# A change to a kernel

A Trainium2 kernel in Tile for eight cores. Each change is traced through the code before it is run; then its result is given, and at the end why.

## The inputs

From the reference program:

~~~python
kernel_name = 'mk_seq_postln_d1_jaxref_r4_c9e7ab'
_drawn_inputs = setup_float32
def setup_float32(seed: int=0):
    np.random.seed(seed)
    _w = jnp.asarray
    def _L0_attn_setup():
        import jax, jax.numpy as jnp
        import numpy as np
        B, T, D_MODEL, D_STATE = (8, 512, 256, 64)
        key = jax.random.key(0)
        ks = jax.random.split(key, 11)
        def lecun(k, shape):
            fan_in = shape[0]
            return jax.random.normal(k, shape, jnp.float32) / jnp.sqrt(jnp.float32(fan_in))
        return {'x': jax.random.normal(ks[0], (B, T, D_MODEL), jnp.float32), 'W_in': lecun(ks[1], (D_MODEL, D_STATE)), 'b_in': jnp.zeros((D_STATE,), jnp.float32), 'W_gate': lecun(ks[2], (D_MODEL, D_MODEL)), 'b_gate': jnp.zeros((D_MODEL,), jnp.float32), 'A': lecun(ks[3], (D_STATE, D_STATE)), 'Bm': lecun(ks[4], (D_STATE, D_STATE)), 'C': lecun(ks[5], (D_MODEL, D_STATE)), 'D': lecun(ks[6], (D_MODEL, D_STATE)), 'W_out': lecun(ks[7], (D_MODEL, D_MODEL)), 'b_out': jnp.zeros((D_MODEL,), jnp.float32)}
    _L0_attn_in = _L0_attn_setup()
    def _L0_ffn_setup():
        import jax, jax.numpy as jnp
        import numpy as np
        def _binarize(w):
            alpha = jax.lax.stop_gradient(jnp.mean(jnp.abs(w), axis=1, keepdims=True))
            bw = alpha * jnp.sign(w)
            return w + jax.lax.stop_gradient(bw - w)
        key = jax.random.key(0)
        k1, k2, k3, k4, k5 = jax.random.split(key, 5)
        D, H = (256, 1024)
        x = jax.random.normal(k1, (64, 196, D), dtype=jnp.float32)
        w1 = jax.random.normal(k2, (H, D), dtype=jnp.float32) * 0.02
        b1 = jax.random.normal(k3, (H,), dtype=jnp.float32) * 0.02
        w2 = jax.random.normal(k4, (D, H), dtype=jnp.float32) * 0.02
        b2 = jax.random.normal(k5, (D,), dtype=jnp.float32) * 0.02
        return {'x': x, 'w1': w1, 'b1': b1, 'w2': w2, 'b2': b2}
    _L0_ffn_in = _L0_ffn_setup()
    _d = {'L0_attn_x': _L0_attn_in['x'], 'L0_attn_W_in': _L0_attn_in['W_in'], 'L0_attn_b_in': _L0_attn_in['b_in'], 'L0_attn_W_gate': _L0_attn_in['W_gate'], 'L0_attn_b_gate': _L0_attn_in['b_gate'], 'L0_attn_A': _L0_attn_in['A'], 'L0_attn_Bm': _L0_attn_in['Bm'], 'L0_attn_C': _L0_attn_in['C'], 'L0_attn_D': _L0_attn_in['D'], 'L0_attn_W_out': _L0_attn_in['W_out'], 'L0_attn_b_out': _L0_attn_in['b_out'], 'L0_ffn_w1': _L0_ffn_in['w1'], 'L0_ffn_b1': _L0_ffn_in['b1'], 'L0_ffn_w2': _L0_ffn_in['w2'], 'L0_ffn_b2': _L0_ffn_in['b2']}
    _x0 = _d['L0_attn_x']
    _d['L0_attn_x'] = jax.random.normal(jax.random.fold_in(jax.random.key(0), 1), (2, 4096, 256), dtype=_x0.dtype)
    del _x0
    return _d
def setup_float32(seed=0):
    import zlib
    import numpy as np
    out = dict(_drawn_inputs(seed))
    spreads = {'L0_attn_b_in': (0.0, 0.52), 'L0_attn_b_gate': (0.0, 0.727), 'L0_attn_b_out': (0.0, 0.1)}
    factors = {'L0_ffn_b1': 8.0, 'L0_ffn_b2': 2.923}
    for name, (base, spread) in spreads.items():
        noise = np.random.default_rng([zlib.crc32(name.encode()), seed]).standard_normal(out[name].shape)
        drawn = base * np.exp(spread * noise) if base else spread * noise
        out[name] = jnp.asarray(drawn.astype(out[name].dtype))
    for name, factor in factors.items():
        out[name] = (out[name] * factor).astype(out[name].dtype)
    return out
def setup_inputs():
    return {k: jnp.asarray(v).astype(jnp.bfloat16) for k, v in setup_float32(0).items()}
~~~

## The kernel

This version passes the check below.

~~~python
import ml_dtypes
import numpy as np
import concourse.bass as bass
import concourse.tile as tile
from concourse import mybir
from concourse.libnrt import PhysicalAddress, logical_to_physical_core_id
from concourse.masks import make_identity
from concourse.replica_groups import get_dma_mask_from_physical
BF = mybir.dt.bfloat16
F16 = mybir.dt.float16
F32 = mybir.dt.float32
AF = mybir.ActivationFunctionType
OP = mybir.AluOpType
AX = mybir.AxisListType
NT = 1024
L = 8
C = 128
HC = 3
WARM = 18
HALF = 64
UC = HALF + HC
EPS = 1e-5
TOL = 2.0 ** -7
BIG = 3e38
NDUMMY = 4
PIECES = ((0, 2), (2, 4), (4, 5), (5, 6), (6, 7), (7, 8))
def input_shard_spec():
    return {}
def kernel(tc, ins, outs):
    nc = tc.nc
    x = ins["L0_attn_x"]
    xf = x[:, :, :].rearrange("b t d -> (b t) d")
    of = outs[0][:, :, :].rearrange("b t d -> (b t) d")
    pid = nc.sync.partition_id()
    live = np.ones(8, np.float32)
    live[[0, 4]] = 0.0
    mtab = nc.inline_tensor(np.repeat(live[:, None], 64, 1))
    hal = HC * L
    ht = np.zeros((8, hal, hal + L * UC), np.float32)
    ht[:, :, 0:hal] = live[:, None, None] * np.eye(hal)
    mr = np.ones((8, 2, L, UC), np.float32)
    mr[:, 0, :, 0:HC] = live[:, None, None]
    ht[:, 0:2, hal:] = mr.reshape(8, 2, L * UC)
    htab = nc.inline_tensor(ht.astype(ml_dtypes.bfloat16))
    ftab = nc.inline_tensor(-np.eye(8, 1, dtype=np.float32))
    with tc.sbuf_pool(name="k", bufs=1) as kp, tc.psum_pool(name="ps", bufs=1) as pp, \
            tc.sbuf_pool(name="wk", bufs=4) as wk, tc.manual_schedule():
        body(tc, nc, ins, xf, of, pid, ftab, mtab, htab, kp, pp, wk)
def body(tc, nc, ins, xf, of, pid, ftab, mtab, htab, kp, pp, wk):
    def rows(nme):
        return ins[nme][:, :].rearrange("(k p) s -> p k s", p=128)
    def sb(shape, name, dt=BF):
        return kp.tile(shape, dt, name=name)
    win = sb([128, 2, 64], "win")
    w1 = sb([128, 8, 256], "w1")
    bm = sb([64, 64], "bm")
    am = sb([64, 64], "am")
    nc.scalar.dma_start(out=win[:], in_=rows("L0_attn_W_in"))
    nc.scalar.dma_start(out=bm[:], in_=ins["L0_attn_Bm"][:, :])
    nc.scalar.dma_start(out=am[:], in_=ins["L0_attn_A"][:, :])
    hm_t = sb([HC * L, HC * L + L * UC], "hm_t")
    pid_a = nc.scalar.partition_id()
    nc.scalar.dma_start(out=hm_t[:], in_=htab[bass.ds(pid_a, 1), :, :].rearrange("o p q -> (o p) q"))
    hd = hm_t[:, 0:HC * L]
    mrow = hm_t[0:2, HC * L:].rearrange("p (j c) -> p j c", j=L)
    ident = sb([128, 128], "ident")
    make_identity(nc, ident[:])
    bsel = sb([128, 2], "bsel")
    nc.gpsimd.memset(bsel[:], 0.0)
    for hf in range(2):
        nc.gpsimd.dma_start(out=bsel[hf * 64:hf * 64 + 64, hf:hf + 1], in_=ins["L0_attn_b_in"][:].unsqueeze(1))
    mask = sb([64, 1], "mask", F32)
    xs = sb([128, L, 256], "xs")
    xh = sb([HC * L, 256], "xh")
    xsrc = xf[bass.ds(pid * NT, NT), :].rearrange("(p j) d -> p j d", p=128)
    hbase = ((pid + 7) % 8) * NT + (NT - HC * L)
    nc.sync.dma_start(out=xs[:, 6:8, :], in_=xsrc[:, 6:8, :])
    nc.sync.dma_start(out=xh[:], in_=xf[bass.ds(hbase, HC * L), :])
    nc.sync.dma_start(out=xs[:, 0:3, :], in_=xsrc[:, 0:3, :])
    nc.sync.dma_start(out=xs[:, 3:6, :], in_=xsrc[:, 3:6, :])
    wg = sb([128, 2, 256], "wg")
    cdr = sb([128, 2, 2, 64], "cdr")
    wo = sb([128, 2, 256], "wo")
    w2 = sb([128, 2, 1024], "w2")
    nc.sync.dma_start(out=mask[:], in_=mtab[bass.ds(pid, 1), :].rearrange("o p -> p o"))
    nc.sync.dma_start(out=w1[:], in_=rows("L0_ffn_w1"))
    nc.sync.dma_start(out=w2[:], in_=rows("L0_ffn_w2"))
    nc.sync.dma_start(out=wo[:], in_=rows("L0_attn_W_out"))
    first = sb([1, 1], "first", F32)
    nc.sync.dma_start(out=first[:], in_=ftab[bass.ds(pid, 1), :])
    brow = sb([10, 128], "brow")
    bb = sb([128, 512], "bb")
    nc.gpsimd.dma_start(out=brow[0:2, :], in_=ins["L0_attn_b_gate"][:].rearrange("(k p) -> k p", p=128))
    nc.gpsimd.dma_start(out=brow[2:10, :], in_=ins["L0_ffn_b1"][:].rearrange("(k p) -> k p", p=128))
    nc.gpsimd.dma_start(out=bb[:, 0:256], in_=ins["L0_attn_b_out"][:].unsqueeze(0).broadcast_to([128, 256]))
    nc.gpsimd.dma_start(out=bb[:, 256:512], in_=ins["L0_ffn_b2"][:].unsqueeze(0).broadcast_to([128, 256]))
    scr = sb([128, 512], "scr")
    nc.vector.memset(scr[:], 0.0)
    tiny = sb([128, 8], "tiny", F32)
    nc.scalar.activation(tiny[:, 0:1], scr[:, 0:1], AF.Gelu)
    nc.scalar.dma_start(out=wg[:], in_=rows("L0_attn_W_gate"))
    nc.scalar.dma_start(out=cdr[:, 0, :, :], in_=rows("L0_attn_C"))
    nc.scalar.dma_start(out=cdr[:, 1, :, :], in_=rows("L0_attn_D"))
    bd = sb([128, 2, 128], "bd")
    nc.vector.memset(bd[:], 0.0)
    wbz = sb([128, 2, 2, 128], "wbz")
    nc.vector.memset(wbz[:], 0.0)
    cdz = sb([128, 2, 2, 256], "cdz")
    winz = sb([128, 2, 2, 128], "winz")
    nc.vector.memset(winz[:], 0.0)
    ident2 = sb([128, 128], "ident2")
    nc.gpsimd.tensor_scalar(ident2[:], ident[:], 2.0, None, OP.mult)
    dd = sb([128, 16], "dd", F32)
    nc.vector.memset(dd[:], 0.0)
    swp = sb([128, 128], "swp", F16)
    nc.gpsimd.tensor_copy(swp[:, 0:64], ident[:, 64:128])
    nc.gpsimd.tensor_copy(swp[:, 64:128], ident[:, 0:64])
    mhalf = sb([128, 2], "mhalf", F32)
    nc.vector.memset(mhalf[:], -0.5)
    nc.gpsimd.memset(cdz[:], 0.0)
    warm = pp.tile([128, 512], F32, name="warm", tag="P3")
    def dummy(n):
        for _ in range(n):
            nc.tensor.matmul(warm[:], scr[:, 0:128], scr[:], start=True, stop=True)
    dummy(NDUMMY)
    winT = sb([64, 2, 128], "winT")
    pw = pp.tile([64, 2, 128], BF, name="pwin", tag="a0")
    for k in range(2):
        nc.tensor.transpose(pw[:, k, :], win[:, k, :], ident[:])
    nc.vector.tensor_copy(winT[:], pw[:])
    dummy(1)
    pwb = pp.tile([128, 2, 64], F32, name="pwb", tag="a1")
    for k in range(2):
        nc.tensor.matmul(pwb[:, k, :], winT[:, k, :], bm[:], start=(k == 0), stop=(k == 1), skip_group_check=True)
    for hf in range(2):
        nc.vector.tensor_copy(bd[hf * 64:hf * 64 + 64, 0, hf * 64:hf * 64 + 64], bm[:])
    dummy(1)
    brb = sb([2, 128], "brb")
    pbb = pp.tile([2, 128], F32, name="pbb", tag="P0")
    nc.tensor.matmul(pbb[:], bsel[:], bd[:, 0, :], start=True, stop=True)
    for hf in range(2):
        nc.vector.tensor_copy(wbz[:, hf, :, hf * 64:hf * 64 + 64], pwb[:])
    nc.vector.tensor_copy(brb[:], pbb[:])
    dummy(1)
    bi32 = sb([128, 1], "bi32", F32)
    for hf in range(2):
        nc.gpsimd.tensor_copy(bd[hf * 64:hf * 64 + 64, 1, hf * 64:hf * 64 + 64], am[:])
    for hf in range(2):
        nc.gpsimd.tensor_copy(winz[:, hf, :, hf * 64:hf * 64 + 64], win[:])
        nc.gpsimd.tensor_copy(bi32[hf * 64:hf * 64 + 64, :], bsel[hf * 64:hf * 64 + 64, hf:hf + 1])
    xT = sb([128, 2, L, C + HC], "xT")
    us = sb([128, L, UC], "us")
    hx = {}
    def xtr_pe(a, b):
        hx[a] = pp.tile([128, 2, b - a, 128], BF, name="ptx", tag={6: "a0", 0: "a1", 3: "P1"}[a])
        for k in range(2):
            for j in range(a, b):
                nc.tensor.transpose(hx[a][:, k, j - a, :], xs[:, j, k * 128:(k + 1) * 128], ident[:])
    def xtr_ev(a, b):
        nc.vector.tensor_copy(xT[:, :, a:b, HC:], hx[a][:])
    def umm(a, b, tag):
        pu = pp.tile([128, b - a, UC], F32, name="pu", tag=tag)
        for k in range(2):
            for hf in range(2):
                nc.tensor.matmul(pu[:], winz[:, hf, k, :], xT[:, k, a:b, hf * HALF:hf * HALF + UC],
                                 start=(k == 0 and hf == 0), stop=(k == 1 and hf == 1))
        nc.vector.tensor_scalar(us[:, a:b, :], pu[:], bi32[:], None, OP.add)
    def umask(a, b):
        nc.vector.tensor_scalar(us[0:64, a:b, 0:HC], us[0:64, a:b, 0:HC], mask[0:64, :], None, OP.mult)
    hw = [sb([128, L, HALF], f"h{q}", F16) for q in range(HC + 1)]
    hm = hw[HC]
    pvs = [None] * (HC + 1)
    START = HC * L - WARM
    def vdir(q, a, b, first):
        if first:
            pvs[q] = pp.tile([128, L, HALF], F32, name="pv", tag=f"v{q % 2}")
        o = pvs[q][:, a:b, :]
        for k in range(2):
            for hf in range(2):
                c0 = hf * HALF + q
                nc.tensor.matmul(o, wbz[:, hf, k, :], xT[:, k, a:b, c0:c0 + HALF], start=(first and k == 0 and hf == 0), stop=False, skip_group_check=True)
        nc.tensor.matmul(o, brb[:], mrow[:, a:b, q:q + HALF], start=False, stop=False, skip_group_check=True)
    def vmm(q, a, b, first):
        if first:
            pvs[q] = pp.tile([128, L, HALF], F32, name="pv", tag=f"v{q % 2}")
        nc.tensor.matmul(pvs[q][:, a:b, :], bd[:, 0, :], us[:, a:b, q:q + HALF], start=first, stop=False, skip_group_check=True)
    def step(s, pre=()):
        q, j = s // L, s % L
        if s > START:
            prev = hw[(s - 1) // L][:, (s - 1) % L, :]
            nc.tensor.matmul(pvs[q][:, j, :], bd[:, 1, :], prev, start=False, stop=(j == L - 1), skip_group_check=True)
        for f in pre:
            f()
        nc.scalar.activation(hw[q][:, j, :], pvs[q][:, j, :], AF.Tanh)
    b32 = sb([128, 10], "b32", F32)
    cd = sb([128, 2, 2, 2, 64], "cd")
    woh = sb([128, 2, 256], "woh")
    tg = sb([128, 2, L, C], "tg")
    qx = sb([128, 2, L, C], "qx")
    x2b = sb([128, L, 256], "x2b")
    sw1T = sb([128, 2, 1024], "sw1T")
    bw2T = sb([128, 8, 256], "bw2T")
    junk = sb([128, 256], "junk")
    s1 = sb([128, 8, 256], "s1")
    s2 = sb([128, 2, 1024], "s2")
    a1 = sb([128, 8], "a1", F32)
    a2 = sb([128, 2, 4], "a2", F32)
    a2s = sb([128, 2], "a2s", F32)
    bbh = sb([128, 256], "bbh")
    Ps = [None] * 4
    def kw(tag):
        d = pp.tile([128, 512], F32, name="kw", tag=tag)
        nc.tensor.matmul(d[:], scr[:, 0:128], scr[:], start=True, stop=True)
    def f_bias():
        pbt = pp.tile([128, 10], BF, name="pbt", tag="a0")
        nc.tensor.transpose(pbt[:], brow[:], ident[0:10, 0:10])
        nc.vector.tensor_scalar(b32[:, 0:2], pbt[:, 0:2], 0.5, None, OP.mult)
        nc.vector.tensor_copy(b32[:, 2:10], pbt[:, 2:10])
    def f_cdup():
        for dup in range(2):
            nc.gpsimd.tensor_copy(cd[:, :, :, dup, :], cdr[:])
    def f_cd():
        pc = pp.tile([128, 2, 256], BF, name="pc", tag="a1")
        for i in range(2):
            for m in range(2):
                nc.tensor.transpose(pc[:, i, m * 128:m * 128 + 128], cd[:, i, m, :, :].rearrange("p a s -> p (a s)"), ident[:])
        for hf in range(2):
            nc.vector.tensor_copy(cdz[hf * 64:hf * 64 + 64, :, hf, :], pc[hf * 64:hf * 64 + 64, :, :])
    gt = {}
    def f_gate(g, m, k, tag):
        gs = slice(g * 4, g * 4 + 4)
        if k == 0:
            gt[g, m] = pp.tile([128, 4, C], F32, name="pg", tag=tag)
        nc.tensor.matmul(gt[g, m][:], wg[:, k, m * 128:m * 128 + 128], xT[:, k, gs, HC:], start=(k == 0), stop=(k == 1))
    def f_gact(g, m, h):
        js = slice(g * 4 + h * 2, g * 4 + h * 2 + 2)
        nc.scalar.activation(tg[:, m, js, :], gt[g, m][:, h * 2:h * 2 + 2, :], AF.Tanh, bias=b32[:, m:m + 1], scale=0.5)
    tm = sb([128, 2, L, C], "tm")
    def f_qx(g, m):
        gs = slice(g * 4, g * 4 + 4)
        nc.vector.tensor_scalar(tm[:, m, gs, :], tg[:, m, gs, :], -1.0, None, OP.add)
        nc.gpsimd.tensor_tensor(qx[:, m, gs, :], tm[:, m, gs, :], xT[:, m, gs, HC:], OP.mult)
    def f_x2b(j):
        nc.gpsimd.tensor_tensor(x2b[:, j, :], xs[:, j, :], bbh[:], OP.add)
    def f_woh():
        nc.vector.tensor_scalar(woh[:], wo[:], 0.5, None, OP.mult)
    def f_P(p):
        Ps[p] = pp.tile([128, 2, 2, 128], F32, name="P", tag=f"P{p}")
        for m in range(2):
            for hf in range(2):
                nc.tensor.matmul(Ps[p][:, m, :, hf * 64:hf * 64 + 64], cdz[:, 1, hf, m * 128:m * 128 + 128],
                                 us[:, 2 * p:2 * p + 2, HC:], start=(m == 0 and hf == 0), stop=False, skip_group_check=True)
    def f_sgn(dst, src):
        nc.vector.tensor_scalar(dst, src, BIG, 1.0, OP.mult, OP.min)
    def f_abs1s(t):
        nc.scalar.activation(junk[:], w1[:, t, :], AF.Abs, scale=1.0 / 256, accum_out=a1[:, t:t + 1])
    def f_abs2(k, t):
        nc.scalar.activation(junk[:], w2[:, k, t * 256:t * 256 + 256], AF.Abs, scale=1.0 / 1024, accum_out=a2[:, k, t:t + 1])
    def f_abs2v(t):
        nc.vector.tensor_reduce(a2[:, 1, t:t + 1], w2[:, 1, t * 256:t * 256 + 256], AX.X, OP.add, apply_absolute_value=True)
    def f_a2(k):
        nc.vector.tensor_reduce(a2s[:, k:k + 1], a2[:, k, :], AX.X, OP.add)
        if k == 1:
            nc.vector.tensor_scalar(a2s[:, 1:2], a2s[:, 1:2], 1.0 / 1024, None, OP.mult)
    def f_scale2(k):
        nc.vector.tensor_scalar(s2[:, k, :], s2[:, k, :], -1.0, a2s[:, k:k + 1], OP.max, OP.mult)
    def f_w1T(k, hh, tag):
        pw = pp.tile([128, 4, 128], BF, name="pw", tag=tag)
        for t in range(4):
            nc.tensor.transpose(pw[:, t, :], s1[:, hh * 4 + t, k * 128:k * 128 + 128], ident[:])
        nc.vector.tensor_scalar(sw1T[:, k, hh * 512:hh * 512 + 512].rearrange("p (t f) -> p t f", t=4), pw[:], -1.0, None, OP.max)
    def f_w2T(k, hh, tag, ev=nc.vector.tensor_copy):
        pw = pp.tile([128, 4, 128], BF, name="pw", tag=tag)
        for t in range(4):
            nc.tensor.transpose(pw[:, t, :], s2[:, k, (hh * 4 + t) * 128:(hh * 4 + t) * 128 + 128], ident[:])
        ev(bw2T[:, hh * 4:hh * 4 + 4, k * 128:k * 128 + 128], pw[:])
    def f_bb():
        nc.vector.tensor_scalar(bbh[:], bb[:, 0:256], 0.5, None, OP.mult)
    fill = {s: [] for s in range(START, (HC + 1) * L)}
    def at(s, f, *a):
        fill[START + s].append(lambda: f(*a))
    at(0, vdir, 1, 6, 8, True)
    at(0, xtr_pe, 3, 6)
    at(0, xtr_ev, 3, 6)
    at(1, vdir, 1, 0, 3, False)
    at(1, f_sgn, s1[:], w1[:])
    at(2, vdir, 1, 3, 6, False)
    at(2, f_bias)
    at(2, f_bb)
    at(2, f_cdup)
    at(3, umm, 3, 6, "P0")
    at(3, umask, 3, 6)
    at(4, umm, 6, 8, "P3")
    at(4, f_gate, 0, 0, 0, "P1")
    at(5, f_gate, 0, 0, 1, "P1")
    at(5, umm, 0, 3, "P0")
    at(5, umask, 0, 3)
    at(5, umask, 6, 8)
    at(6, f_gate, 0, 1, 0, "P2")
    at(6, f_w1T, 0, 0, "a0")
    at(7, f_gate, 0, 1, 1, "P2")
    at(7, vmm, 2, 0, 8, True)
    at(8, f_cd)
    at(8, f_gate, 1, 0, 0, "P1")
    at(9, f_gate, 1, 0, 1, "P1")
    at(9, f_w1T, 1, 0, "a0")
    at(9, f_sgn, s2[:], w2[:])
    at(10, f_gate, 1, 1, 0, "P2")
    at(10, f_P, 0)
    at(10, f_qx, 0, 0)
    at(10, f_qx, 0, 1)
    at(11, f_gate, 1, 1, 1, "P2")
    for j in range(4):
        at(10 + j // 2, f_abs2v, j)
    at(12, f_w1T, 0, 1, "a0")
    at(12, f_a2, 1)
    at(12, f_P, 3)
    at(12, f_qx, 1, 0)
    at(13, f_w1T, 1, 1, "a1")
    at(13, f_scale2, 1)
    at(14, f_P, 1)
    at(14, f_qx, 1, 1)
    at(14, f_woh)
    at(15, vmm, 3, 0, 8, True)
    at(15, f_P, 2)
    at(16, f_w2T, 1, 0, "a0")
    at(17, f_w2T, 1, 1, "a1")
    for t, s in enumerate((3, 4, 5)):
        at(s, f_abs1s, t)
    gl = [(0, 0, 6), (0, 1, 8), (1, 0, 10), (1, 1, 12)]
    for g, m, s in gl:
        at(s, f_gact, g, m, 0)
        at(s + 1, f_gact, g, m, 1)
    for t in range(4):
        at(14 + t, f_abs2, 0, t)
    for j in range(8):
        at((3, 4, 5, 6, 11, 11, 14, 14)[j], f_x2b, j)
    x1 = sb([128, L, 256], "x1")
    x1b = sb([128, L, 256], "x1b")
    x1T = sb([128, 2, L, 128], "x1T")
    evs = [sb([128, 8, (b - a) * 256 + (4 if a == 0 else 0)], f"ev{a}") for a, b in PIECES]
    nc.gpsimd.memset(evs[0][:, :, 2 * 256:], 0.0)
    T = {}
    def stats(srcs):
        n = len(srcs)
        st = wk.tile([128, 2, 6], F32, name="st")
        mv = wk.tile([128, 2, 2], F32, name="mv")
        rs = wk.tile([128, 2], F32, name="rs")
        for i in range(n):
            nc.vector.bn_stats(st[:, i, :], srcs[i])
        for i in range(n):
            nc.vector.bn_aggr(mv[:, i, :], st[:, i, :])
        nc.vector.tensor_scalar(rs[:, 0:n], mv[:, 0:n, 1], EPS, None, OP.add)
        nc.gpsimd.tensor_tensor(rs[:, 0:n], rs[:, 0:n], mhalf[:, 0:n], OP.pow)
        return mv, rs
    def negb(mv, rs, n):
        nb = wk.tile([128, 2], F32, name="nb")
        nc.vector.scalar_tensor_tensor(nb[:, 0:n], mv[:, 0:n, 0], -1.0, rs[:, 0:n], OP.mult, OP.mult)
        return nb
    def norms(dsts, srcs, mv, rs, eng, nb=None):
        n = len(srcs)
        if eng is nc.scalar and nb is None:
            nb = negb(mv, rs, n)
        for i in range(n):
            if eng is nc.vector:
                nc.vector.tensor_scalar(dsts[i], srcs[i], mv[:, i, 0:1], rs[:, i:i + 1], OP.subtract, OP.mult)
            else:
                nc.scalar.activation(dsts[i], srcs[i], AF.Identity, bias=nb[:, i:i + 1], scale=rs[:, i:i + 1])
    def S1(p):
        j = 2 * p
        for m in range(2):
            for hf in range(2):
                nc.tensor.matmul(Ps[p][:, m, :, hf * 64:hf * 64 + 64], cdz[:, 0, hf, m * 128:m * 128 + 128],
                                 hm[:, j:j + 2, :], start=False, stop=(m == 1 and hf == 1), skip_group_check=True)
    def E1(p):
        e = wk.tile([128, 2, 2, 128], BF, name="e")
        nc.vector.scalar_tensor_tensor(e[:], tg[:, :, 2 * p:2 * p + 2, :], 1.0, Ps[p][:], OP.add, OP.mult)
        T["e", p] = e
    def E2(p, eng=None):
        (eng or nc.vector).tensor_tensor(T["e", p][:], T["e", p][:], qx[:, :, 2 * p:2 * p + 2, :], OP.subtract)
    def PR(j):
        return Ps[j // 2][:, j % 2, :, :].rearrange("p a b -> p (a b)")
    def S2r(p, i):
        pr = PR(2 * p + i)
        nc.tensor.matmul(pr, ident2[:], x2b[:, 2 * p + i, :], start=(i == 0), stop=False, skip_group_check=True)
        for k in range(2):
            nc.tensor.matmul(pr, T["e", p][:, k, i, :], woh[:, k, :], start=False, stop=(i == 1 and k == 1), skip_group_check=True)
    def S2s(p):
        T["s1", p] = stats([PR(2 * p), PR(2 * p + 1)])
    def S2(p):
        S2r(p, 0)
        S2r(p, 1)
        S2s(p)
    def S3(p, eng, nb=None):
        norms([x1[:, 2 * p, :], x1[:, 2 * p + 1, :]], [PR(2 * p), PR(2 * p + 1)], *T["s1", p], eng, nb)
    def S3b(j):
        nc.gpsimd.tensor_tensor(x1b[:, j, :], x1[:, j, :], bb[:, 256:512], OP.add)
    def S4(p, ev, tag="a1"):
        px = pp.tile([128, 2, 2, 128], BF, name="px", tag=tag)
        for i in range(2):
            for k in range(2):
                nc.tensor.transpose(px[:, k, i, :], x1[:, 2 * p + i, k * 128:k * 128 + 128], ident[:])
        ev(x1T[:, :, 2 * p:2 * p + 2, :], px[:])
    def F1(i, t):
        a, b = PIECES[i]
        if t == 0:
            T["ge", i] = wk.tile([128, 8, 2, 128], BF, name="ge", bufs=3)
        ph = pp.tile([128, b - a, 128], F32, name="ph", tag=("v0", "v1", "a0")[t % 3])
        for k in range(2):
            nc.tensor.matmul(ph[:], sw1T[:, k, t * 128:t * 128 + 128], x1T[:, k, a:b, :], start=(k == 0), stop=(k == 1))
        nc.scalar.activation(T["ge", i][:, t, 0:b - a, :], ph[:], AF.Gelu, bias=b32[:, 2 + t:3 + t], scale=a1[:, t:t + 1])
    def F2(i, t):
        a, b = PIECES[i]
        if t == 0:
            T["po", i] = pp.tile([128, 2, 256], F32, name="po", tag=f"P{i % 4}")
            for j in range(a, b):
                nc.tensor.matmul(T["po", i][:, j - a, :], ident[:], x1b[:, j, :], start=(j == a), stop=False, skip_group_check=True)
        for j in range(a, b):
            nc.tensor.matmul(T["po", i][:, j - a, :], T["ge", i][:, t, j - a, :], bw2T[:, t, :],
                             start=False, stop=(t == 7), skip_group_check=True)
    def F3s(i):
        a, b = PIECES[i]
        T["s2", i] = stats([T["po", i][:, j - a, :] for j in range(a, b)])
    def F3(i, eng=None):
        a, b = PIECES[i]
        src = [T["po", i][:, j - a, :] for j in range(a, b)]
        norms([evs[i][:, 0, k * 256:k * 256 + 256] for k in range(b - a)], src, *T["s2", i], eng or nc.vector)
    root0 = pid == 0
    def send(cc, i):
        a, b = PIECES[i]
        ev = evs[i]
        for arm in tc.SwitchCoreId([mybir.EngineType.Pool], n=128):
            r = arm.logical % 8
            def phys(rank):
                return logical_to_physical_core_id(arm.logical - r + rank, arm.node_id_4)
            root = phys(0)
            pa = PhysicalAddress.from_phys(root)
            if r == 0:
                cc.wait_entry_barrier(synchronizes=[ev[:]])
                tot = sum(bin(get_dma_mask_from_physical(phys(s), root)).count("1") for s in range(1, 8))
                cc.wait_inc(cc.sems[i], tot, acquire=[ev[:]])
            else:
                cc.remote_dma(ev[:, r, :], ev[:, 0, :], remote_sem=cc.sems[i], pid=pa.pnc, routing_id=pa.rid,
                              dma_engine_mask=get_dma_mask_from_physical(int(arm) % 128, root))
        dst = of.rearrange("(s p j) d -> p s (j d)", s=8, p=128)[:, :, a * 256:b * 256]
        nc.sync.dma_start(out=dst, in_=ev[:, :, 0:(b - a) * 256], cond=root0)
    PW = (PIECES[0][1] - PIECES[0][0]) * 256
    pay = evs[0][:, :, PW:PW + 4].bitcast(F16)
    gap = sb([128, HALF - 1], "gap", F16)
    sw = sb([128, 8], "sw", F16)
    dm = sb([128, 1], "dm", BF)
    flag = sb([1, 1], "flag", F32)
    flagi = sb([1, 1], "flagi", mybir.dt.int32)
    def boundary():
        nc.gpsimd.tensor_tensor(gap[:], hw[HC - 1][:, L - 1, 1:HALF], hm[:, L - 1, 0:HALF - 1], OP.subtract)
        nc.gpsimd.tensor_copy(pay[:, 0, 1:2], hm[:, L - 1, HALF - 1:HALF])
        nc.gpsimd.tensor_copy(pay[:, 0, 2:3], hw[HC - 1][:, L - 1, 0:1])
        nc.vector.tensor_reduce(pay[:, 0, 0:1], gap[:], AX.X, OP.max, apply_absolute_value=True)
    def verdict_a():
        psw = pp.tile([128, 8], F32, name="psw", tag="a1")
        nc.tensor.matmul(psw[:], swp[:], pay[:, :, 2], start=True, stop=True)
        nc.vector.tensor_copy(dd[:, 0:8], pay[:, :, 0])
        nc.vector.tensor_tensor(dd[0:64, 8:16], pay[0:64, :, 1], psw[0:64, :], OP.subtract)
        for a, b in ((0, 3), (4, 7)):
            nc.vector.tensor_tensor(dd[64:128, 8 + a:8 + b], pay[64:128, a:b, 1], psw[64:128, a + 1:b + 1], OP.subtract)
        nc.vector.tensor_reduce(dm[:], dd[:], AX.X, OP.max, apply_absolute_value=True)
    def verdict_b():
        pdm = pp.tile([1, 128], BF, name="pdm", tag="a1")
        nc.tensor.transpose(pdm[:], dm[:], ident[:])
        nc.vector.tensor_reduce(flag[:], pdm[:], AX.X, OP.max)
        nc.vector.tensor_scalar(flag[:], flag[:], TOL, None, OP.is_le)
        nc.vector.tensor_scalar(flag[:], flag[:], -1.0, first[:], OP.add, OP.mult)
        nc.vector.tensor_copy(flagi[:], flag[:])
    def exact():
        xq = sb([128, 2, 256], "xq")
        xqT = sb([128, 2, 2, 128], "xqT")
        uq = sb([128, 128], "uq")
        hq = sb([128, 129], "hq", F16)
        tq = sb([128, 2, 128], "tq")
        eq = sb([128, 2, 128], "eq")
        mq = sb([128, 2, 128], "mq")
        xb = sb([128, 256], "xb")
        y1 = sb([128, 256], "y1")
        y1T = sb([128, 2, 128], "y1T")
        gq = sb([128, 8, 128], "gq")
        yo = sb([128, 2, 256], "yo")
        sq = sb([128, 6], "sq", F32)
        vq = sb([128, 2], "vq", F32)
        rq = sb([128, 1], "rq", F32)
        def ln(dst, src):
            nc.vector.bn_stats(sq[:], src)
            nc.vector.bn_aggr(vq[:], sq[:])
            nc.vector.tensor_scalar(rq[:], vq[:, 1:2], EPS, None, OP.add)
            nc.gpsimd.tensor_tensor(rq[:], rq[:], mhalf[:, 0:1], OP.pow)
            nc.vector.tensor_scalar(dst, src, vq[:, 0:1], rq[:], OP.subtract, OP.mult)
        nc.vector.memset(hq[:], 0.0)
        with tc.For_i(0, 4096, 128) as i:
            for hf in range(2):
                nc.sync.dma_start(out=xq[:, hf, :], in_=xf[bass.ds(i + hf * 4096, 128), :])
            px = pp.tile([128, 2, 2, 128], BF, name="qpx", tag="a0")
            for k in range(2):
                for hf in range(2):
                    nc.tensor.transpose(px[:, k, hf, :], xq[:, hf, k * 128:k * 128 + 128], ident[:])
            nc.vector.tensor_copy(xqT[:], px[:])
            pu = pp.tile([128, 128], F32, name="qpu", tag="a1")
            for k in range(2):
                for hf in range(2):
                    nc.tensor.matmul(pu[:], winz[:, hf, k, :], xqT[:, k, hf, :],
                                     start=(k == 0 and hf == 0), stop=(k == 1 and hf == 1))
            nc.vector.tensor_scalar(uq[:], pu[:], bi32[:], None, OP.add)
            pv = pp.tile([128, 128], F32, name="qpv", tag="v0")
            nc.tensor.matmul(pv[:], bd[:, 0, :], uq[:], start=True, stop=False, skip_group_check=True)
            for t in range(128):
                nc.tensor.matmul(pv[:, t:t + 1], bd[:, 1, :], hq[:, t:t + 1], start=False, stop=(t == 127), skip_group_check=True)
                nc.scalar.activation(hq[:, t + 1:t + 2], pv[:, t:t + 1], AF.Tanh)
            for hf in range(2):
                pg = pp.tile([128, 2, 128], F32, name="qpg", tag="P0")
                pd = pp.tile([128, 2, 128], F32, name="qpd", tag="P1")
                for m in range(2):
                    ms = slice(m * 128, m * 128 + 128)
                    for k in range(2):
                        nc.tensor.matmul(pg[:, m, :], wg[:, k, ms], xqT[:, k, hf, :], start=(k == 0), stop=(k == 1))
                    nc.scalar.activation(tq[:, m, :], pg[:, m, :], AF.Tanh, bias=b32[:, m:m + 1], scale=0.5)
                    nc.tensor.matmul(pd[:, m, :], cdz[:, 1, hf, ms], uq[:], start=True, stop=False)
                    nc.tensor.matmul(pd[:, m, :], cdz[:, 0, hf, ms], hq[:, 1:129], start=False, stop=True)
                nc.vector.scalar_tensor_tensor(eq[:], tq[:], 1.0, pd[:], OP.add, OP.mult)
                nc.vector.scalar_tensor_tensor(mq[:], tq[:], -1.0, xqT[:, :, hf, :], OP.add, OP.mult)
                nc.vector.tensor_tensor(eq[:], eq[:], mq[:], OP.subtract)
                nc.vector.tensor_tensor(xb[:], xq[:, hf, :], bbh[:], OP.add)
                pr = pp.tile([128, 256], F32, name="qpr", tag="P2")
                nc.tensor.matmul(pr[:], ident2[:], xb[:], start=True, stop=False)
                for k in range(2):
                    nc.tensor.matmul(pr[:], eq[:, k, :], woh[:, k, :], start=False, stop=(k == 1))
                ln(y1[:], pr[:])
                py = pp.tile([128, 2, 128], BF, name="qpy", tag="a0")
                for k in range(2):
                    nc.tensor.transpose(py[:, k, :], y1[:, k * 128:k * 128 + 128], ident[:])
                nc.vector.tensor_copy(y1T[:], py[:])
                for t in range(8):
                    ph = pp.tile([128, 128], F32, name="qph", tag=("v1", "P3")[t % 2])
                    for k in range(2):
                        nc.tensor.matmul(ph[:], sw1T[:, k, t * 128:t * 128 + 128], y1T[:, k, :], start=(k == 0), stop=(k == 1))
                    nc.scalar.activation(gq[:, t, :], ph[:], AF.Gelu, bias=b32[:, 2 + t:3 + t], scale=a1[:, t:t + 1])
                nc.vector.tensor_tensor(xb[:], y1[:], bb[:, 256:512], OP.add)
                po = pp.tile([128, 256], F32, name="qpo", tag="P2")
                nc.tensor.matmul(po[:], ident[:], xb[:], start=True, stop=False)
                for t in range(8):
                    nc.tensor.matmul(po[:], gq[:, t, :], bw2T[:, t, :], start=False, stop=(t == 7))
                ln(yo[:, hf, :], po[:])
                nc.sync.dma_start(out=of[bass.ds(i + hf * 4096, 128), :], in_=yo[:, hf, :])
            nc.vector.tensor_copy(hq[:, 0:1], hq[:, 128:129])
    xtr_pe(6, 8)
    xtr_ev(6, 8)
    phx = pp.tile([128, 2, HC * L], BF, name="phx", tag="P2")
    for k in range(2):
        nc.tensor.transpose(phx[:, k, :], xh[:, k * 128:(k + 1) * 128], hd)
    nc.vector.tensor_copy(xT[:, :, :, 0:HC], phx[:].rearrange("p k (c j) -> p k j c", j=L))
    vdir(0, 6, 8, True)
    xtr_pe(0, 3)
    xtr_ev(0, 3)
    for s in range(START, HC * L):
        step(s)
        for f in fill[s]:
            f()
    NP = len(PIECES)
    with tc.collective(replica_groups=[list(range(8))], shared_outs=[e[:] for e in evs], sems=NP) as cc:
        ffn = [[("F1", 0, t)] for t in range(8)]
        for i in range(1, NP + 1):
            for t in range(8):
                ffn.append(([("F1", i, t)] if i < NP else []) + [("F2", i - 1, t)])
            ffn[-1].append(("F3s", i - 1))
            if i > 1:
                ffn[-1] += [("F3", i - 2), ("S", i - 2)]
        ffn.append([("F3", NP - 1), ("S", NP - 1)])
        def run(n):
            for _ in range(n):
                for it in ffn.pop(0) if ffn else ():
                    if it[0] == "F1":
                        F1(*it[1:])
                    elif it[0] == "F2":
                        F2(*it[1:])
                    elif it[0] == "F3s":
                        F3s(it[1])
                    elif it[0] == "F3":
                        F3(it[1], nc.scalar if it[1] == NP - 2 else nc.vector)
                    else:
                        send(cc, it[1])
        base = HC * L
        AC, VC = nc.scalar.copy, nc.vector.tensor_copy
        f_a2(0)
        f_scale2(0)
        step(base)
        f_abs1s(3)
        step(base + 1)
        f_abs1s(4)
        S1(0)
        E1(0)
        E2(0)
        step(base + 2)
        f_abs1s(5)
        step(base + 3)
        f_abs1s(6)
        S1(1)
        step(base + 4)
        f_abs1s(7)
        S2r(0, 0)
        E1(1)
        step(base + 5)
        S2r(0, 1)
        S2s(0)
        E2(1)
        step(base + 6)
        S1(2)
        S2r(1, 0)
        step(base + 7)
        boundary()
        S2r(1, 1)
        S1(3)
        f_w2T(0, 0, "a0", nc.scalar.copy)
        E1(2)
        nb0 = negb(*T["s1", 0], 2)
        S3(0, nc.scalar, nb0)
        E2(2)
        S2s(1)
        f_w2T(0, 1, "a1", nc.scalar.copy)
        S4(0, AC)
        E1(3)
        E2(3)
        S2r(2, 0)
        S2r(2, 1)
        S3(1, nc.vector)
        run(4)
        S2s(2)
        S2r(3, 0)
        S2r(3, 1)
        S4(1, VC)
        S2s(3)
        S3(2, nc.vector)
        S3b(0)
        S3b(1)
        run(4)
        S3(3, nc.vector)
        S3b(2)
        S3b(3)
        run(2)
        S4(2, VC)
        S3b(4)
        S3b(5)
        run(2)
        S4(3, VC)
        S3b(6)
        S3b(7)
        while len(ffn) > 9:
            run(1)
        verdict_a()
        while ffn:
            run(1)
        verdict_b()
    with tc.If(nc.values_load(flagi[:], min_val=0, max_val=1) != 0):
        exact()
~~~

## The check

Each version is built for the chip and then run in the instruction-level simulator with its race detector on. The run must end, and the outputs must be finite and agree with the reference within bounds. A version can fail by a data race, a semaphore race, a deadlock, NaN or inf, wrong values, a read of memory that it has not written, or a refusal by the build. The simulator fills memory that was never written with NaN and refuses most reads of bytes that still belong to an earlier tile. Tile gives a tile its slot at its first write; tiles of one tag take their slots in the order in which the code first writes them, while other ready work may be reordered; a deadlock over slots is found when the kernel is built.

## Change 1, to the kernel above

~~~diff
--- before.py
+++ after.py
@@ -170,11 +170,19 @@
     hw = [sb([128, L, HALF], f"h{q}", F16) for q in range(HC + 1)]
     hm = hw[HC]
     pvs = [None] * (HC + 1)
+    pvb = None
     START = HC * L - WARM
-    def vdir(q, a, b, first):
+    def PV(q, a):
+        return pvb if q == 1 and a >= 3 else pvs[q]
+    def vdir(q, a, b, first, tag=None):
+        nonlocal pvb
         if first:
-            pvs[q] = pp.tile([128, L, HALF], F32, name="pv", tag=f"v{q % 2}")
-        o = pvs[q][:, a:b, :]
+            tl = pp.tile([128, L, HALF], F32, name="pv", tag=tag or f"v{q % 2}")
+            if tag:
+                pvb = tl
+            else:
+                pvs[q] = tl
+        o = PV(q, a)[:, a:b, :]
         for k in range(2):
             for hf in range(2):
                 c0 = hf * HALF + q
@@ -184,14 +192,12 @@
         if first:
             pvs[q] = pp.tile([128, L, HALF], F32, name="pv", tag=f"v{q % 2}")
         nc.tensor.matmul(pvs[q][:, a:b, :], bd[:, 0, :], us[:, a:b, q:q + HALF], start=first, stop=False, skip_group_check=True)
-    def step(s, pre=()):
+    def step(s):
         q, j = s // L, s % L
         if s > START:
             prev = hw[(s - 1) // L][:, (s - 1) % L, :]
-            nc.tensor.matmul(pvs[q][:, j, :], bd[:, 1, :], prev, start=False, stop=(j == L - 1), skip_group_check=True)
-        for f in pre:
-            f()
-        nc.scalar.activation(hw[q][:, j, :], pvs[q][:, j, :], AF.Tanh)
+            nc.tensor.matmul(PV(q, j)[:, j, :], bd[:, 1, :], prev, start=False, stop=(j == L - 1), skip_group_check=True)
+        nc.scalar.activation(hw[q][:, j, :], PV(q, j)[:, j, :], AF.Tanh)
     b32 = sb([128, 10], "b32", F32)
     cd = sb([128, 2, 2, 2, 64], "cd")
     woh = sb([128, 2, 256], "woh")
@@ -264,11 +270,14 @@
             nc.vector.tensor_scalar(a2s[:, 1:2], a2s[:, 1:2], 1.0 / 1024, None, OP.mult)
     def f_scale2(k):
         nc.vector.tensor_scalar(s2[:, k, :], s2[:, k, :], -1.0, a2s[:, k:k + 1], OP.max, OP.mult)
-    def f_w1T(k, hh, tag):
+    def f_scale1(hh):
+        for t in range(hh * 4, hh * 4 + 4):
+            nc.vector.tensor_scalar(s1[:, t, :], s1[:, t, :], -1.0, a1[:, t:t + 1], OP.max, OP.mult)
+    def f_w1T(k, hh, tag, ev=nc.vector.tensor_copy):
         pw = pp.tile([128, 4, 128], BF, name="pw", tag=tag)
         for t in range(4):
             nc.tensor.transpose(pw[:, t, :], s1[:, hh * 4 + t, k * 128:k * 128 + 128], ident[:])
-        nc.vector.tensor_scalar(sw1T[:, k, hh * 512:hh * 512 + 512].rearrange("p (t f) -> p t f", t=4), pw[:], -1.0, None, OP.max)
+        ev(sw1T[:, k, hh * 512:hh * 512 + 512].rearrange("p (t f) -> p t f", t=4), pw[:])
     def f_w2T(k, hh, tag, ev=nc.vector.tensor_copy):
         pw = pp.tile([128, 4, 128], BF, name="pw", tag=tag)
         for t in range(4):
@@ -279,62 +288,60 @@
     fill = {s: [] for s in range(START, (HC + 1) * L)}
     def at(s, f, *a):
         fill[START + s].append(lambda: f(*a))
-    at(0, vdir, 1, 6, 8, True)
-    at(0, xtr_pe, 3, 6)
-    at(0, xtr_ev, 3, 6)
-    at(1, vdir, 1, 0, 3, False)
+    for t, s in enumerate((2, 3, 4, 5, 6, 15, 16, 17)):
+        at(s, f_abs1s, t)
+    at(0, vdir, 1, 6, 8, True, "P3")
+    at(1, vdir, 1, 0, 3, True)
     at(1, f_sgn, s1[:], w1[:])
     at(2, vdir, 1, 3, 6, False)
-    at(2, f_bias)
-    at(2, f_bb)
     at(2, f_cdup)
     at(3, umm, 3, 6, "P0")
+    at(3, f_bias)
+    at(3, f_bb)
     at(3, umask, 3, 6)
-    at(4, umm, 6, 8, "P3")
+    at(4, umm, 6, 8, "P2")
     at(4, f_gate, 0, 0, 0, "P1")
-    at(5, f_gate, 0, 0, 1, "P1")
     at(5, umm, 0, 3, "P0")
     at(5, umask, 0, 3)
     at(5, umask, 6, 8)
-    at(6, f_gate, 0, 1, 0, "P2")
-    at(6, f_w1T, 0, 0, "a0")
-    at(7, f_gate, 0, 1, 1, "P2")
-    at(7, vmm, 2, 0, 8, True)
-    at(8, f_cd)
-    at(8, f_gate, 1, 0, 0, "P1")
-    at(9, f_gate, 1, 0, 1, "P1")
-    at(9, f_w1T, 1, 0, "a0")
-    at(9, f_sgn, s2[:], w2[:])
-    at(10, f_gate, 1, 1, 0, "P2")
-    at(10, f_P, 0)
-    at(10, f_qx, 0, 0)
-    at(10, f_qx, 0, 1)
-    at(11, f_gate, 1, 1, 1, "P2")
+    at(5, f_scale1, 0)
+    at(6, f_gate, 0, 0, 1, "P1")
+    at(7, f_gate, 0, 1, 0, "P2")
+    at(7, f_w1T, 0, 0, "a0")
+    at(8, f_gate, 0, 1, 1, "P2")
+    at(8, vmm, 2, 0, 8, True)
+    at(9, f_cd)
+    at(10, f_gate, 1, 0, 0, "P1")
+    at(10, f_w1T, 1, 0, "a0")
+    at(10, f_sgn, s2[:], w2[:])
+    at(11, f_gate, 1, 0, 1, "P1")
+    at(11, f_P, 0)
+    at(11, f_qx, 0, 0)
+    at(11, f_qx, 0, 1)
+    at(12, f_gate, 1, 1, 0, "P2")
+    at(12, f_P, 3)
+    at(13, f_gate, 1, 1, 1, "P2")
+    at(13, kw, "a0")
     for j in range(4):
-        at(10 + j // 2, f_abs2v, j)
-    at(12, f_w1T, 0, 1, "a0")
-    at(12, f_a2, 1)
-    at(12, f_P, 3)
-    at(12, f_qx, 1, 0)
-    at(13, f_w1T, 1, 1, "a1")
-    at(13, f_scale2, 1)
+        at(12 + j // 2, f_abs2v, j)
     at(14, f_P, 1)
-    at(14, f_qx, 1, 1)
-    at(14, f_woh)
-    at(15, vmm, 3, 0, 8, True)
-    at(15, f_P, 2)
-    at(16, f_w2T, 1, 0, "a0")
-    at(17, f_w2T, 1, 1, "a1")
-    for t, s in enumerate((3, 4, 5)):
-        at(s, f_abs1s, t)
-    gl = [(0, 0, 6), (0, 1, 8), (1, 0, 10), (1, 1, 12)]
+    at(14, vmm, 3, 0, 8, True)
+    at(14, f_qx, 1, 0)
+    at(15, kw, "a1")
+    at(15, f_a2, 1)
+    at(15, f_scale2, 1)
+    at(16, f_P, 2)
+    at(16, kw, "a1")
+    at(16, f_qx, 1, 1)
+    at(16, f_woh)
+    at(17, kw, "a0")
+    at(17, f_scale1, 1)
+    gl = [(0, 0, 7), (0, 1, 9), (1, 0, 11), (1, 1, 13)]
     for g, m, s in gl:
         at(s, f_gact, g, m, 0)
         at(s + 1, f_gact, g, m, 1)
-    for t in range(4):
-        at(14 + t, f_abs2, 0, t)
     for j in range(8):
-        at((3, 4, 5, 6, 11, 11, 14, 14)[j], f_x2b, j)
+        at((3, 4, 5, 6, 12, 12, 16, 16)[j], f_x2b, j)
     x1 = sb([128, L, 256], "x1")
     x1b = sb([128, L, 256], "x1b")
     x1T = sb([128, 2, L, 128], "x1T")
@@ -408,7 +415,7 @@
         ph = pp.tile([128, b - a, 128], F32, name="ph", tag=("v0", "v1", "a0")[t % 3])
         for k in range(2):
             nc.tensor.matmul(ph[:], sw1T[:, k, t * 128:t * 128 + 128], x1T[:, k, a:b, :], start=(k == 0), stop=(k == 1))
-        nc.scalar.activation(T["ge", i][:, t, 0:b - a, :], ph[:], AF.Gelu, bias=b32[:, 2 + t:3 + t], scale=a1[:, t:t + 1])
+        nc.scalar.activation(T["ge", i][:, t, 0:b - a, :], ph[:], AF.Gelu, bias=b32[:, 2 + t:3 + t])
     def F2(i, t):
         a, b = PIECES[i]
         if t == 0:
@@ -540,7 +547,7 @@
                     ph = pp.tile([128, 128], F32, name="qph", tag=("v1", "P3")[t % 2])
                     for k in range(2):
                         nc.tensor.matmul(ph[:], sw1T[:, k, t * 128:t * 128 + 128], y1T[:, k, :], start=(k == 0), stop=(k == 1))
-                    nc.scalar.activation(gq[:, t, :], ph[:], AF.Gelu, bias=b32[:, 2 + t:3 + t], scale=a1[:, t:t + 1])
+                    nc.scalar.activation(gq[:, t, :], ph[:], AF.Gelu, bias=b32[:, 2 + t:3 + t])
                 nc.vector.tensor_tensor(xb[:], y1[:], bb[:, 256:512], OP.add)
                 po = pp.tile([128, 256], F32, name="qpo", tag="P2")
                 nc.tensor.matmul(po[:], ident[:], xb[:], start=True, stop=False)
@@ -555,9 +562,11 @@
     for k in range(2):
         nc.tensor.transpose(phx[:, k, :], xh[:, k * 128:(k + 1) * 128], hd)
     nc.vector.tensor_copy(xT[:, :, :, 0:HC], phx[:].rearrange("p k (c j) -> p k j c", j=L))
-    vdir(0, 6, 8, True)
     xtr_pe(0, 3)
     xtr_ev(0, 3)
+    vdir(0, 6, 8, True)
+    xtr_pe(3, 6)
+    xtr_ev(3, 6)
     for s in range(START, HC * L):
         step(s)
         for f in fill[s]:
@@ -587,43 +596,46 @@
                         send(cc, it[1])
         base = HC * L
         AC, VC = nc.scalar.copy, nc.vector.tensor_copy
-        f_a2(0)
-        f_scale2(0)
         step(base)
-        f_abs1s(3)
+        f_abs2(0, 0)
+        kw("a1")
         step(base + 1)
-        f_abs1s(4)
+        f_abs2(0, 1)
+        f_w1T(0, 1, "a0")
+        step(base + 2)
+        f_abs2(0, 2)
         S1(0)
         E1(0)
         E2(0)
-        step(base + 2)
-        f_abs1s(5)
         step(base + 3)
-        f_abs1s(6)
+        f_abs2(0, 3)
+        f_w1T(1, 1, "a1")
+        step(base + 4)
         S1(1)
-        step(base + 4)
-        f_abs1s(7)
+        kw("a0")
+        E1(1)
+        E2(1)
+        step(base + 5)
         S2r(0, 0)
-        E1(1)
-        step(base + 5)
+        step(base + 6)
         S2r(0, 1)
         S2s(0)
-        E2(1)
-        step(base + 6)
+        step(base + 7)
         S1(2)
+        for hh in range(2):
+            f_w2T(1, hh, f"a{hh}", nc.scalar.copy)
         S2r(1, 0)
-        step(base + 7)
-        boundary()
         S2r(1, 1)
         S1(3)
-        f_w2T(0, 0, "a0", nc.scalar.copy)
         E1(2)
         nb0 = negb(*T["s1", 0], 2)
+        E2(2)
+        f_a2(0)
+        f_scale2(0)
+        S2s(1)
         S3(0, nc.scalar, nb0)
-        E2(2)
-        S2s(1)
-        f_w2T(0, 1, "a1", nc.scalar.copy)
-        S4(0, AC)
+        S4(0, AC, "a0")
+        boundary()
         E1(3)
         E2(3)
         S2r(2, 0)
@@ -634,6 +646,8 @@
         S2r(3, 0)
         S2r(3, 1)
         S4(1, VC)
+        for hh in range(2):
+            f_w2T(0, hh, f"a{hh}")
         S2s(3)
         S3(2, nc.vector)
         S3b(0)
~~~

### Trace

1. The hunks in order.
 - `pvb`, `PV`, `vdir(..., tag)`: phase q=1 is split over two PSUM tiles, columns j 0..2 on tag v1 and j 3..7 on another tag.
 - `step` loses `pre` and goes through `PV`.
 - `f_scale1` is new and rewrites `s1` in place. `f_w1T` now evacuates with a copy.
 - The `fill` table is reordered: tags P0–P3, a0, a1, v0, v1, with `kw` matmuls added.
 - `F1` and `exact` drop `scale=a1`.
 - The prologue moves `vdir(0)` after `xtr_ev(0, 3)` and puts `xtr(3, 6)` ahead of the loop.
 - The tail moves `f_abs2`, `f_w1T`, `f_w2T`, `f_a2`, `f_scale2` and `boundary`; `S4(0)` takes a0.

2. Index base. `START = 24 - 18 = 6`, so `at(n)` runs after `step(6+n)`, n = 0..17 covering s = 6..23. Steps 24..31 are written by hand. No caller passes `pre`.

3. Does every q=1 access find its own tile? After step 6, `vdir(1, 6, 8, True, "P3")` sets `pvb`; its first matmul has start=True, and `PV(1, 6)` gives `pvb`. After step 7, `vdir(1, 0, 3, True)` has no tag and sets `pvs[1]` on v1, where `PV(1, 0)` points. After step 8, `vdir(1, 3, 6, False)` goes to `pvb`. Step 8 (j=0) uses `pvs[1]`; step 10 (j=2) the same; step 11 (j=3) uses `pvb`, written three steps earlier; step 15 (j=7) also. Columns 0..2 of `pvb` and 3..7 of `pvs[1]` are never written and never read. `nonlocal pvb` names a local of `body`, so the binding reaches `PV`.

4. Do the written bits hold? The Trainium skill's PSUM page says that a first matmul clears the bits of the whole bank, and a later one without the flag overwrites where the bit is clear. In `pvb` the start on 6:8 comes first; 3:6 then finds clear bits, overwrites on k=0, hf=0 and adds afterwards. Each later `step` adds to its own column. In `pvs[1]` the start covers 0:3. That tile never receives stop=True, but the same page gives the last flag no effect, the matmuls carry `skip_group_check`, and the next v1 tile, `vmm(3)`, opens with start=True.

5. Tag P3: `warm`, `pvb`, `f_P(3)`. The last read of `pvb` is step 15; `f_P(3)` is at 12, after step 18. The order closes.

6. Tag P2: `phx`, `umm(6, 8)` at 4, gate (0,1) at 7–8, gate (1,1) at 12–13, `f_P(2)` at 16. The readers are `f_gact(0, 1)` at 9–10 and `f_gact(1, 1)` at 13–14; at 13 the gate matmul is registered before the activation. Each tile is fully read before the next one's first write.

7. Tag P1: `hx[3]` (evacuated before the loop), gate (0,0) at 4 and 6 with readers at 7 and 8, gate (1,0) at 10–11 with readers at 11 and 12, `f_P(1)` at 14. At 11 the k=1 matmul precedes `f_gact`. P0: `pbb`, `umm(3, 6)` at 3, `umm(0, 3)` at 5, `f_P(0)` at 11. All are serial.

8. Tags v0 and v1: `pvs[0]` ends at step 7 and `vmm(2)` comes at 8, ahead of step 16. `pvs[1]` ends at step 10 and `vmm(3)` comes at 14. `vmm(2)` reads all eight j of `us`: `umm` runs at 3, 4, 5 and `umask` at 3, 5, 5, all before 8.

9. Is `a1` complete when `f_scale1` reads it? `f_abs1s` t = 0..7 sits at 2, 3, 4, 5, 6, 15, 16, 17 and is registered first. At 5, t=3 therefore precedes `f_scale1(0)`, which uses t = 0..3. At 17, t=7 precedes `f_scale1(1)`. `s1` is written by `f_sgn` at 1. `f_w1T` with hh=0 comes at 7 and 10, with hh=1 after step 25 and step 27. Scaling is applied exactly once per row before its transposes.

10. Is the result still the same function? Before, ±1 was multiplied by alpha inside Gelu's scale. Now sw1T holds ±alpha in bf16, one rounding of about 0.2 to 0.4 per cent per row, as the w2 path does through `f_scale2`. `exact` drops the scale too, matching the shared `sw1T`. Small against an output after layer normalisation.

11. Other producers. `f_bb` at 3 is registered before `f_x2b(0)` at 3. `f_bias` at 3 precedes `f_gact` at 7. `f_cdup` at 2, `f_cd` at 9, `f_P(0)` at 11. `f_qx(0, ·)` at 11 needs `tg` from 7–10; `f_qx(1, 0)` at 14 needs 11–12; `f_qx(1, 1)` at 16 needs 13–14. `f_woh` is at 16, before `S2r(0, 0)` after step 29. `x2b` 6 and 7 are at 16.

12. w2. `f_sgn` of `s2` at 10; `f_abs2v` at 12–13; `f_a2(1)`, `f_scale2(1)` at 15; `f_w2T(1, ·)` after step 31. For k=0, `f_abs2` runs after steps 24..27, then `f_a2(0)`, `f_scale2(0)`, and `f_w2T(0, ·)` after `S4(1)`. Does F2 read `bw2T` too early? The first eight `ffn` entries hold only F1; `run(4)` twice consumes them, and `f_w2T(0)` stands before the second. The first F2 comes in the later `run(2)`.

13. Tags a0/a1 in the tail. a0: kw (17), w1T(0,1), kw, w2T(1,0), S4(0), F1 t=2, w2T(0,0), F1 t=5, then F1 t=2 and t=5 of the later pieces. a1: kw (15, 16), kw, w1T(1,1), w2T(1,1), S4(1), w2T(0,1), S4(2), S4(3), psw, pdm. Could an evacuation sit behind something that waits for it? The ACT order is step 31's tanh, two w2T copies, S3(0), the S4(0) copy, Gelu; each waits only for PE work written earlier. DVE evacuates S4(1) before w2T(0). No cycle. `kw` reads `scr`, set by memset, writes one full bank, and has no reader.

14. Tail data. S1(0) after step 26 reads h of 24–25; S1(1) after 28 reads 26–27; S1(2) and S1(3) follow 31. `boundary` follows 31 as well and still precedes `send(0)`; `evs[0]`'s tail was memset on Pool earlier. `T["s1", 0]` exists before `negb`. Four `wk` slots per tag serve the four `e` tiles and the four stats of `S2s`.

15. Weighing. Nothing found fails. The riskiest new access is the P3 share: `pvb` is live from step 6 to step 15, and `f_P(3)` at 12 comes after it. Next is `f_scale1` reading `a1`, closed by the registration order. What remains is the added rounding and any unseen check of an unstopped group, which `skip_group_check` argues against. The forecast is a pass.

Verdict before the run: it passes the check (chance of passing: 88 in 100).

### Result

The version passed the check.

## Why change 1 passed

A near version read memory that it had not written, or went out of bounds:

~~~text
concourse.bass_interp.WorkerFailure: Worker process crashed during simulation: 1 (exit code 1), 2 (exit code 1), 3 (exit code 1), 4 (exit code 1), 5 (exit code 1), 6 (exit code 1), 7 (exit code 1), 8 (exit code 1)
Worker 1 raised RuntimeError: Attempt to read data for sbuf tensor a1_225 (id: 53) accessed memory that's uninitialized
(The other workers' errors are in this exception's `raised`, and on stderr.)
~~~

From that version to this one:

~~~diff
--- before.py
+++ after.py
@@ -289,4 +289,6 @@
     def at(s, f, *a):
         fill[START + s].append(lambda: f(*a))
+    for t, s in enumerate((2, 3, 4, 5, 6, 15, 16, 17)):
+        at(s, f_abs1s, t)
     at(0, vdir, 1, 6, 8, True, "P3")
     at(1, vdir, 1, 0, 3, True)
@@ -335,6 +337,4 @@
     at(17, kw, "a0")
     at(17, f_scale1, 1)
-    for t, s in enumerate((2, 3, 4, 5, 6, 15, 16, 17)):
-        at(s, f_abs1s, t)
     gl = [(0, 0, 7), (0, 1, 9), (1, 0, 11), (1, 1, 13)]
     for g, m, s in gl:
~~~

The place most easily broken is the new read of `a1`. `f_scale1` multiplies the rows of `s1` by `a1[:, t:t + 1]`, and `f_abs1s` is the only writer of that column. Both run from the `fill` lists in the order in which `at` appended them.

Two lists hold a writer and its reader together. At 5 stand `f_abs1s` for t=3 and `f_scale1(0)`, which reads columns 0 to 3. At 17 stand `f_abs1s` for t=7 and `f_scale1(1)`, which reads columns 4 to 7. The passing version has `for t, s in enumerate((2, 3, 4, 5, 6, 15, 16, 17)):` ahead of every other `at`, so each writer comes first.

The near version has the same loop after `at(17, f_scale1, 1)`. Both readers then precede their last writer. Its message names `a1_225` as uninitialized. The likely first pair is `f_scale1(0)` reading column 3 before `f_abs1s(3)`, since step 11 precedes step 23; the message names neither instruction.

The rule comes from the code, whose dependencies follow the written order, and from the check, which refuses a read of unwritten memory.

The split of q=1 also holds: `PV` sends j below 3 to `pvs[1]` and the rest to `pvb`, whose last read at step 15 precedes `at(12, f_P, 3)`.

On a chip. No chip run of this version is shown, and a pass in the simulator leaves that open.

The trace in hindsight. Step 9 decided it: it placed t=3 before `f_scale1(0)` at 5 and t=7 before `f_scale1(1)` at 17 by registration order, which is exactly what the near version lacks. Step 15 ranked this second, after P3.

Step 13 is false in "each waits only for PE work written earlier". `S3(0, nc.scalar, nb0)` also waits for `nb0` from the Vector engine and for `rs`, whose pow is a Pool instruction. All of these are written earlier, so its finding of no cycle stands.

The result settles, for the builder and the simulator, step 15's two remaining doubts, about a check of the unstopped group and about the added rounding.

To carry over. Where deferred work is kept in per-step lists, and a change adds a reader in the same step as its writer, check the order in which the two were appended, not only their step numbers.
